# A change to a kernel

A Trainium2 kernel in Tile for eight cores. Each change is traced through the code before it is run; then its result is given, and at the end why.

## The inputs

From the reference program:

~~~python
kernel_name = 'mk_prb_d1_jaxref_r8_ab3586'
~~~

The reference program's inputs, by name, type and shape, before any split over the cores:

~~~text
L0_attn_input_seq_embs: bfloat16 [1, 2048, 256]
L0_attn_Wq: bfloat16 [256, 256]
L0_attn_Wk: bfloat16 [256, 256]
L0_attn_Wv: bfloat16 [256, 256]
L0_ffn_w_ln1: bfloat16 [256]
L0_ffn_wq: bfloat16 [256, 256]
L0_ffn_bq: bfloat16 [256]
L0_ffn_wk: bfloat16 [256, 256]
L0_ffn_bk: bfloat16 [256]
L0_ffn_wv: bfloat16 [256, 256]
L0_ffn_bv: bfloat16 [256]
L0_ffn_wo: bfloat16 [256, 256]
L0_ffn_w_ln2: bfloat16 [256]
L0_ffn_w_router: bfloat16 [256, 8]
L0_ffn_w_gate_e: bfloat16 [8, 256, 176]
L0_ffn_w_up_e: bfloat16 [8, 256, 176]
L0_ffn_w_down_e: bfloat16 [8, 176, 256]
L0_ffn_w_sh_gate: bfloat16 [256, 704]
L0_ffn_w_sh_up: bfloat16 [256, 704]
L0_ffn_w_sh_down: bfloat16 [704, 256]
L0_ffn_w_sh_eg: bfloat16 [256, 1]
~~~

## The kernel

This version passes the check below.

~~~python
import contextlib
import numpy as np
import ml_dtypes
import concourse.bass as bass
from concourse.kernels.custom_comms.mesh import tile_mesh_allgather_device
from concourse import mybir
F32 = mybir.dt.float32
BF = mybir.dt.bfloat16
FH = mybir.dt.float16
I32 = mybir.dt.int32
A = mybir.AluOpType
ACT = mybir.ActivationFunctionType
AX = mybir.AxisListType
RG = [list(range(8))]
EB = 82.0
def input_shard_spec():
    return {}
def _consts():
    inv = 1.0 / 1000000.0 ** (np.arange(0, 16, 2, dtype=np.float64) / 16)
    ang = np.arange(2048, dtype=np.float64)[:, None] * inv[None, :]
    ang = np.concatenate([ang, ang], 1)
    cos, sin = np.cos(ang), np.sin(ang)
    sgn = np.where(np.arange(16) < 8, -1.0, 1.0)[None, :]
    rt = np.concatenate([cos * 0.25, sin * sgn * 0.25, cos, sin * sgn], 1)
    mA = np.zeros((16, 16))
    for dp in range(16):
        for h in range(16):
            if h < 15 - dp:
                mA[dp, h] = -30000.0
    sel9 = np.zeros((9, 17 * 128))
    for c in range(2112):
        sel9[min(c // 176, 8), c] = 1
    ks = np.zeros((128, 132))
    ks[0, [0, 64]] = 1.0
    ks[1, [32, 96]] = 1.0
    ks[:, 128] = 1.002 / 2
    ks[:, 129] = 1.0
    ks[[0, 32, 64, 96], 129] = 0.0
    ks[0:2, 0:128] *= 1.006 / 4
    return dict(
        ks=np.concatenate([np.eye(128), ks], 1).astype(np.float32),
        rt=rt.astype(np.float16),
        ident=np.eye(128).astype(np.float16),
        mA=np.tile(mA.reshape(1, 256), (128, 1)).astype(np.float16),
        sel9=sel9.astype(np.float16),
    )
def kernel(tc, ins, outs):
    nc = tc.nc
    out = outs[0]
    I = {k.replace("L0_ffn_", "").replace("L0_attn_", "a_"): v[tuple([slice(None)] * len(v.shape))] for k, v in ins.items()}
    x = I["a_input_seq_embs"]
    C = {k: nc.inline_tensor(v, name="cst_" + k) for k, v in _consts().items()}
    V, S, G, T, SP = nc.vector, nc.scalar, nc.gpsimd, nc.tensor, nc.sync
    with contextlib.ExitStack() as st:
        st.enter_context(tc.block(schedule_with_timeline_sim=True))
        sb = st.enter_context(tc.sbuf_pool(name="sb", bufs=1))
        wk = st.enter_context(tc.sbuf_pool(name="wk", bufs=2))
        pp = st.enter_context(tc.sbuf_pool(name="pp", bufs=6))
        ps_s = st.enter_context(tc.psum_pool(name="ps_s", bufs=3))
        ps_a = st.enter_context(tc.psum_pool(name="ps_a", bufs=1))
        ps_m = st.enter_context(tc.psum_pool(name="ps_m", bufs=1))
        def t_(shape, dt, name, pool=sb, **k):
            return pool.tile(shape, dt, name=name, **k)
        def psm(dt=F32, n=512):
            return ps_m.tile([128, n], dt, name="m", tag="m")
        def pss(dt=F32, n=512):
            return ps_s.tile([128, 2, n], dt, name="s", tag="s")
        avb = ps_a.tile([128, 512], F32, name="avb")
        av = avb[:, 0:256]
        pid = SP.partition_id()
        xo = t_([128, 2, 256], BF, "xo")
        rt = t_([128, 2, 64], FH, "rt")
        xv = x[0].rearrange("(t n) c -> n t c", t=2)
        SP.dma_start(out=xo[:], in_=xv[bass.ds(pid * 128, 128)])
        rv = C["rt"][:, :].rearrange("(t n) c -> n t c", t=2)
        SP.dma_start(out=rt[:], in_=rv[bass.ds(pid * 128, 128)])
        wst = t_([128, 2, 768], BF, "wst")
        bia = t_([128, 512], BF, "bia")
        def ldw(i, n):
            S.dma_start(out=wst[:, :, 256 * i:256 * i + 256], in_=I[n].rearrange("(t p) c -> p t c", p=128))
        idt = t_([128, 128], FH, "idt")
        S.dma_start(out=idt[:], in_=C["ident"][:, :])
        identh = idt[:]
        wln1 = t_([128, 2], BF, "wln1")
        S.dma_start(out=wln1[:], in_=I["w_ln1"].rearrange("(t p) -> p t", p=128))
        ldw(0, "wq")
        ldw(1, "wk")
        ldw(2, "wv")
        mskA = t_([128, 256], FH, "mskA")
        maskA = mskA[:]
        kst = t_([128, 260], F32, "kst")
        identf, ksel, ksel1 = kst[:, 0:128], kst[0:2, 128:256], kst[:, 257:258]
        S.dma_start(out=kst[:], in_=C["ks"][:, :])
        for i, n in enumerate(["bq", "bk"]):
            SP.dma_start(out=bia[:, 256 * i:256 * i + 256], in_=I[n].unsqueeze(0).to_broadcast([128, 256]))
        SP.dma_start(out=mskA[:], in_=C["mA"][:, :])
        wA = t_([128, 3, 2, 256], BF, "wA")
        for i, n in enumerate(["a_Wq", "a_Wk", "a_Wv"]):
            SP.dma_start(out=wA[:, i, :, :], in_=I[n].rearrange("(t p) c -> p t c", p=128))
        wo = t_([128, 2, 256], BF, "wo")
        SP.dma_start(out=wo[:], in_=I["wo"].rearrange("(s p) c -> p s c", p=128))
        wln2 = t_([128, 2], BF, "wln2")
        SP.dma_start(out=wln2[:], in_=I["w_ln2"].rearrange("(t p) -> p t", p=128))
        wr = t_([128, 2, 9], BF, "wr")
        SP.dma_start(out=wr[:, :, 0:8], in_=I["w_router"].rearrange("(t p) e -> p t e", p=128))
        SP.dma_start(out=wr[:, :, 8:9], in_=I["w_sh_eg"].rearrange("(t p) e -> p t e", p=128))
        bvT = t_([128, 2], BF, "bvT")
        SP.dma_start(out=bvT[:], in_=I["bv"].rearrange("(t p) -> p t", p=128))
        sel9 = t_([9, 17 * 128], FH, "sel9")
        SP.dma_start(out=sel9[:], in_=C["sel9"][:, :])
        qa = [t_([128, 1024], FH, f"qa{t}") for t in range(2)]
        ka = [t_([128, 1024], FH, f"ka{t}") for t in range(2)]
        qf = [t_([128, 1024], FH, f"qf{t}") for t in range(2)]
        vext = [t_([128, 8, 64], BF, f"vext{t}") for t in range(2)]
        vsend = [t_([128, 8, 2, 32], BF, f"vsend{t}") for t in range(2)]
        qkp = [t_([128, 8, 2, 2, 32], FH, f"qkp{t}") for t in range(2)]
        eb = t_([128, 1], F32, "eb")
        for t in range(2):
            V.memset(qkp[t][:], 0.0)
            V.memset(qkp[t][:, :, 1, :, 0:1], -1.0)
            G.memset(vsend[t][:, :, :, 16:32], 0.0)
            G.memset(vsend[t][:, :, :, 16:17], 1.0)
        kbm = [t_([2, 16], F32, f"kbm{t}") for t in range(2)]
        kmat = [t_([128, 8], F32, f"kmat{t}") for t in range(2)]
        kpad = t_([128, 2, 272], FH, "kpad")
        vpad = t_([128, 2, 272], FH, "vpad")
        G.memset(kpad[:], 0.0)
        G.memset(vpad[:], 0.0)
        def rsqrt(y, v, shape, pool):
            V.tensor_scalar(y.bitcast(I32), v.bitcast(I32), -0.5, 1597463007.0, A.mult, A.add)
            a = pool.tile(shape, F32, name="rsa", tag="rsa")
            for _ in range(2):
                V.tensor_tensor(out=a[:], in0=v, in1=y, op=A.mult)
                V.scalar_tensor_tensor(out=a[:], in0=a[:], scalar=-0.5, in1=y, op0=A.mult, op1=A.mult)
                V.scalar_tensor_tensor(out=y, in0=a[:], scalar=1.5, in1=y, op0=A.add, op1=A.mult)
        pwr = t_([128, 1], F32, "pwr")
        G.memset(pwr[:], -0.5)
        s6 = t_([128, 2, 6], F32, "s6")
        mv = t_([128, 2, 2], F32, "mv")
        xc = t_([128, 2, 256], FH, "xc")
        vs = t_([128, 2, 2], F32, "vs")
        sd = t_([128, 2, 2], F32, "sd")
        rr = t_([128, 2, 2], F32, "rr")
        for t in range(2):
            V.bn_stats(s6[:, t, :], xo[:, t, :])
            V.bn_aggr(mv[:, t, :], s6[:, t, :])
            V.tensor_scalar(xc[:, t, :], xo[:, t, :], mv[:, t, 0:1], None, A.subtract)
            V.tensor_scalar(vs[:, t, 0:1], mv[:, t, 1:2], 1.0 + 1e-6, 1e-11, A.mult, A.add)
            V.tensor_scalar(vs[:, t, 1:2], mv[:, t, 1:2], 1e-5, None, A.add)
            S.activation(sd[:, t, :], vs[:, t, :], ACT.Sqrt)
            V.reciprocal(rr[:, t, :], sd[:, t, :])
        w1f = t_([128, 2], F32, "w1f")
        V.tensor_copy(w1f[:], wln1[:])
        w2f = t_([128, 2], F32, "w2f")
        G.tensor_copy(w2f[:], wln2[:])
        hT = t_([128, 2, 2, 128], FH, "hT")
        def project(t):
            pt = pss(FH, 1024)
            for kt in range(2):
                T.transpose(pt[:, kt, 0:128], xc[:, t, 128 * kt:128 * kt + 128], identh)
            for kt in range(2):
                V.tensor_scalar(hT[:, t, kt, :], pt[:, kt, 0:128], w1f[:, kt:kt + 1], None, A.mult)
            pj = pss()
            for x_ in (1, 0):
                for kt in range(2):
                    T.matmul(pj[:, x_, 0:256], lhsT=hT[:, t, kt, :], rhs=wst[:, kt, 256 * x_:256 * x_ + 256],
                             start=kt == 0, stop=kt == 1)
            pv = psm()
            for kt in range(2):
                T.matmul(pv[:, 0:256], lhsT=hT[:, t, kt, :], rhs=wst[:, kt, 512:768], start=kt == 0, stop=kt == 1)
            qk = wk.tile([128, 2, 16, 16], FH, name="qk")
            rtv = rt[:, t, :].rearrange("p (x s e) -> p x s e", x=2, s=2)
            t1 = wk.tile([128, 2, 16, 16], FH, name="t1")
            t2 = wk.tile([128, 2, 16, 16], FH, name="t2")
            sqs = wk.tile([128, 2, 16, 16], F32, name="sqs")
            n2 = wk.tile([128, 2, 16], F32, name="n2")
            for x_ in (1, 0):
                V.scalar_tensor_tensor(out=qk[:, x_].rearrange("p h d -> p (h d)"), in0=pj[:, x_, 0:256], scalar=rr[:, t, 0:1],
                                       in1=bia[:, 256 * x_:256 * x_ + 256], op0=A.mult, op1=A.add)
                S.activation(sqs[:, x_].rearrange("p h d -> p (h d)"), qk[:, x_].rearrange("p h d -> p (h d)"), ACT.Square)
                for hf in range(2):
                    (V, G)[x_].tensor_tensor(out=t2[:, x_, :, 8 * hf:8 * hf + 8], in0=qk[:, x_, :, 8 - 8 * hf:16 - 8 * hf],
                                             in1=rtv[:, x_, 1, 8 * hf:8 * hf + 8].unsqueeze(1).to_broadcast([128, 16, 8]),
                                             op=A.mult)
            V.tensor_tensor(out=t1[:], in0=qk[:], in1=rtv[:, :, 0, :].unsqueeze(2).to_broadcast([128, 2, 16, 16]), op=A.mult)
            kn = wk.tile([128, 16], F32, name="kn")
            qn = qkp[t][:, :, 0, :, 0]
            if t == 0:
                V.tensor_reduce(n2[:, 1, :], sqs[:, 1], axis=AX.X, op=A.add)
                S.activation(kn[:], n2[:, 1, :], ACT.Sqrt)
                V.tensor_reduce(n2[:, 0, :], sqs[:, 0], axis=AX.X, op=A.add)
                S.activation(qn, n2[:, 0, :].rearrange("p (s e) -> p s e", e=2), ACT.Sqrt)
            else:
                for x_ in (1, 0):
                    V.tensor_reduce(n2[:, x_, :], sqs[:, x_], axis=AX.X, op=A.add)
                ny = wk.tile([128, 2, 16], F32, name="ny")
                G.tensor_scalar(ny[:].bitcast(I32), n2[:].bitcast(I32), 0.5, 532487669.0, A.mult, A.add)
                nr = wk.tile([128, 2, 16], F32, name="nr")
                V.reciprocal(nr[:], ny[:])
                G.tensor_tensor(out=nr[:], in0=n2[:], in1=nr[:], op=A.mult)
                G.tensor_tensor(out=ny[:], in0=ny[:], in1=nr[:], op=A.add)
                G.tensor_scalar(kn[:], ny[:, 1, :], 0.5, None, A.mult)
                G.tensor_scalar(qn, ny[:, 0, :].rearrange("p (s e) -> p s e", e=2), 0.5, None, A.mult)
            S.activation(vsend[t][:, :, :, 0:16], pv[:, 0:256].rearrange("p (s h d) -> p s h d", s=8, h=2), ACT.Copy,
                         scale=rr[:, t, 0:1])
            if t == 0:
                warm = t_([128, 1], F32, "warm")
                S.activation(warm[:], n2[:, 0, 0:1], ACT.Exp, scale=0.0)
                V.tensor_scalar(eb[:], warm[:], EB, None, A.mult)
            for x_ in range(2):
                V.tensor_tensor(out=qkp[t][:, :, x_, :, 1:17],
                                in0=t1[:, x_].rearrange("p (s e) d -> p s e d", e=2),
                                in1=t2[:, x_].rearrange("p (s e) d -> p s e d", e=2), op=A.add)
            yield
            kT = pss()[:, 0, :]
            T.transpose(kT[0:16, 0:128], kn[:], identf)
            kmx = wk.tile([16, 1], F32, name="kmx")
            V.tensor_reduce(kmx[:], kT[0:16, 0:128], axis=AX.X, op=A.max)
            pq = psm(FH, 1024)
            for i in range(8):
                T.transpose(pq[:, 128 * i:128 * i + 128], qkp[t][:, i].rearrange("p x e d -> p (x e d)"), identh)
            qkT = t_([128, 8, 128], FH, f"qkT{t}")
            S.activation(qkT[:, 0:4, :].rearrange("p i n -> p (i n)"), pq[:, 0:512], ACT.Copy)
            V.tensor_copy(qkT[:, 4:8, :].rearrange("p i n -> p (i n)"), pq[:, 512:1024])
            with tc.collective(replica_groups=RG, shared_outs=[kbm[t][:, 0:8], qa[t][0:64, :], ka[t][0:64, :], vext[t][:]],
                               sems=3) as cc:
                s0, s1, s2 = cc.sems
                n0 = cc.remote_dma_broadcast_einops(kbm[t][:, 0:8].rearrange("e (r n) -> e r n", n=1), kmx[:], remote_sem=s0,
                                                    rearrange="R (S e) n -> S e R n")
                n = 0
                for x_ in range(2):
                    n += cc.remote_dma_broadcast_einops((qa, ka)[x_][t][0:64, :].rearrange("p (r n) -> p r n", r=8),
                                                        qkT[64 * x_:64 * x_ + 64], remote_sem=s1, rearrange="R p S n -> S p R n")
                n2_ = cc.remote_dma_broadcast_einops(vext[t][:], vsend[t][:].rearrange("p s h f -> p s (h f)"),
                                                     remote_sem=s2, rearrange="R p S f -> S p R f")
                cc.wait_inc(s0, n0, acquire=[kbm[t][:, 0:8]])
                cc.wait_inc(s1, n, acquire=[qa[t][0:64, :], ka[t][0:64, :]])
                cc.wait_inc(s2, n2_, acquire=[vext[t][:]])
            yield
        def shifts(t):
            V.tensor_tensor_scan(kbm[t][:, 8:16], kbm[t][:, 0:8], kbm[t][:, 0:8], kbm[0][:, 15:16] if t else 0.0, A.max, A.max)
            pk = pss()[:, 0, :]
            T.matmul(pk[:, 0:8], lhsT=ksel, rhs=kbm[t][:, 8:16], start=True, stop=True)
            S.activation(kmat[t][:], pk[:, 0:8], ACT.Identity, bias=ksel1)
        wg = t_([128, 2, 2112], BF, "wg")
        wu = t_([128, 2, 2112], BF, "wu")
        wd = t_([128, 17, 256], BF, "wd")
        def load_experts(part):
            def gate(*regions):
                if part:
                    for r_ in regions:
                        G.tensor_copy(r_, vext[part - 1][0:r_.shape[0], 0, 0:1])
            def routed(w, n, kt):
                gate(w[:, kt, 0:1])
                SP.dma_start(out=w[:, kt, 0:1408].rearrange("p (e i) -> p e i", e=8),
                             in_=I[n][:, 128 * kt:128 * kt + 128, :].rearrange("e p i -> p e i"))
            def shared(w, n):
                gate(w[:, 0, 1408:1409])
                SP.dma_start(out=w[:, :, 1408:2112], in_=I[n].rearrange("(t p) i -> p t i", p=128))
            if part == 0:
                routed(wg, "w_gate_e", 0)
                shared(wg, "w_sh_gate")
            elif part == 1:
                routed(wg, "w_gate_e", 1)
                shared(wu, "w_sh_up")
            else:
                routed(wu, "w_up_e", 0)
                routed(wu, "w_up_e", 1)
                gate(wd[:, 0, 0:1], wd[:, 11, 0:1], wd[0:64, 16, 0:1])
                SP.dma_start(out=wd[:, 0:11, :], in_=I["w_down_e"].rearrange("e i h -> (e i) h").rearrange("(t p) h -> p t h", p=128))
                SP.dma_start(out=wd[:, 11:16, :], in_=I["w_sh_down"][0:640, :].rearrange("(t p) h -> p t h", p=128))
                SP.dma_start(out=wd[0:64, 16, :], in_=I["w_sh_down"][640:704, :])
        load_experts(0)
        def prep(c):
            t, lc = c // 2, 512 * (c % 2)
            for b in range(4 * (c % 2), 4 * (c % 2) + 4):
                o, i_, k_ = qf[t][0:64, 128 * b:128 * b + 128], qa[t][0:64, 128 * b:128 * b + 128], kmat[t][0:64, b:b + 1]
                if c == 0 and b < 2:
                    S.activation(o, i_, ACT.Copy, scale=k_)
                else:
                    V.tensor_scalar(o, i_, k_, None, A.mult)
            if c:
                SP.dma_start(out=qf[t][64:128, lc:lc + 512], in_=qf[t][0:64, lc:lc + 512])
            if c % 2 == 0:
                SP.dma_start(out=ka[t][64:128, :], in_=ka[t][0:64, :])
        pcap = t_([128, 128], BF, "pcap")
        G.memset(pcap[:], 3.0e38)
        G.affine_select(out=pcap[:], in_=pcap[:], pattern=[[1, 128]], compare_op=A.is_ge, fill=0.0, base=0,
                        channel_multiplier=-1)
        csend = [t_([128, 8, 2, 32], F32, f"csend{t}") for t in range(2)]
        crecv = [t_([128, 16, 32], F32, f"crecv{t}") for t in range(2)]
        ptiles = {}
        last_p = [None]
        def scores(c, kb):
            t, lc = c // 2, 512 * (c % 2)
            w0 = max(0, kb - 4 * c) * 128
            s = pss()
            for h in range(2):
                g = 32 * (h + 2 * (kb % 2 if 4 * c + kb >= 8 else 0))
                T.matmul(s[:, h, w0:512], lhsT=ka[kb // 8][g:g + 32, 128 * (kb % 8):128 * (kb % 8) + 128],
                         rhs=qf[t][g:g + 32, lc + w0:lc + 512], start=True, stop=True, tile_position=(g, 0))
            return s
        def expo(c, kb, s):
            w0 = max(0, kb - 4 * c) * 128
            p = pp.tile([128, 2, 512], BF, name="p")
            S.activation(p[:, :, w0:512], s[:, :, w0:512], ACT.Exp, bias=eb[:])
            if kb >= 4 * c:
                V.tensor_tensor(out=p[:, :, w0:w0 + 128], in0=p[:, :, w0:w0 + 128],
                                in1=pcap[:].unsqueeze(1).to_broadcast([128, 2, 128]), op=A.min)
            ptiles[c, kb] = p
            last_p[0] = p
        def avm(c, kb):
            b0 = max(0, kb - 4 * c)
            p = ptiles.pop((c, kb))
            for h in range(2):
                for j in range(4):
                    T.matmul(av[32 * j:32 * j + 32, 128 * h + 32 * b0:128 * h + 128].rearrange("p (b i) -> p b i", i=32),
                             lhsT=vext[kb // 8][:, kb % 8, 32 * h:32 * h + 32],
                             rhs=p[:, h, :].rearrange("k (b j i) -> k j b i", j=4, i=32)[:, j, b0:, :],
                             start=kb == 0 and h == 0, stop=kb == 4 * c + 3 and h == 1, tile_position=(0, 32 * j))
            if kb == 4 * c + 3:
                for h in range(2):
                    V.transpose(csend[c // 2][:, 4 * (c % 2):4 * (c % 2) + 4, h, :],
                                av[:, 128 * h:128 * h + 128].rearrange("p (b e) -> p b e", e=32))
                if c % 2 == 1:
                    t = c // 2
                    with tc.collective(replica_groups=RG, shared_outs=[crecv[t][:]], sems=1) as cc:
                        (rs,) = cc.sems
                        n = cc.remote_dma_broadcast_einops(crecv[t][:].rearrange("p (r h) f -> p r (h f)", h=2),
                                                           csend[t][:].rearrange("p s h f -> p s (h f)"),
                                                           remote_sem=rs, rearrange="R p S f -> S p R f")
                        cc.wait_inc(rs, n, acquire=[crecv[t][:]])
        xn = t_([128, 2, 256], F32, "xn")
        xnb = t_([128, 2, 256], FH, "xnb")
        xnT = t_([128, 2, 2, 128], FH, "xnT")
        waT = t_([128, 2, 3, 256], BF, "waT")
        base = t_([128, 2, 256], F32, "base")
        bx = t_([128, 2, 256], F32, "bx")
        xnv = t_([128, 2, 256], F32, "xnv")
        bvr = t_([128, 2, 128], BF, "bvr")
        G.tensor_copy(bvr[:], bvT[:].unsqueeze(2).to_broadcast([128, 2, 128]))
        identb = t_([128, 128], BF, "identb")
        G.tensor_copy(identb[:], identh)
        def prepA():
            for t in range(2):
                V.tensor_scalar(xn[:, t, :], xo[:, t, :], mv[:, t, 0:1], rr[:, t, 1:2], A.subtract, A.mult)
                G.tensor_copy(xnb[:, t, :], xn[:, t, :])
                yield
            for i in range(3):
                pw = psm(BF, 1024)
                pwv = pw[:, 0:512].rearrange("p (k o) -> p k o", k=2)
                for it in range(2):
                    for ot in range(2):
                        T.transpose(pwv[:, it, 128 * ot:128 * ot + 128], wA[:, i, ot, 128 * it:128 * it + 128], identb)
                V.tensor_copy(waT[:, :, i, :].rearrange("p k (d h) -> p k h d", d=16),
                              pwv.rearrange("p k (h d) -> p k h d", h=16))
                yield
            px = psm(FH, 1024)
            pxv = px[:, 0:512].rearrange("p (t k n) -> p t k n", t=2, k=2)
            for t in range(2):
                for kt in range(2):
                    T.transpose(pxv[:, t, kt, :], xnb[:, t, 128 * kt:128 * kt + 128], identh)
            V.tensor_copy(xnT[:], pxv)
            yield
            pb = psm()
            for kt in range(2):
                T.matmul(pb[:, 0:256], lhsT=bvr[:, kt, :], rhs=wo[:, kt, :], start=kt == 0, stop=kt == 1)
            V.tensor_tensor(out=xnv[:], in0=pb[:, 0:256].unsqueeze(1).to_broadcast([128, 2, 256]), in1=xn[:], op=A.add)
            yield
        def win(tl, t, outer, inner, d0, nd):
            b = tl[:, t, :]
            return bass.AP(b.tensor, b.offset + 1 + d0 * outer, [b.ap[0], (outer, nd), (inner, 16), (1, 16)])
        def branchA(t, eng1, eng2):
            qA = wk.tile([128, 256], FH, name="qA")
            for i in range(3):
                if i == 0:
                    pa = psm()
                if i == 2:
                    pa = psm()
                o = pa[:, 256 * (i % 2):256 * (i % 2) + 256]
                for it in range(2):
                    T.matmul(o, lhsT=xnT[:, t, it, :], rhs=waT[:, it, i, :], start=it == 0, stop=it == 1)
                V.tensor_copy((qA[:], kpad[:, t, 16:272], vpad[:, t, 16:272])[i], o)
                yield
            prod = t_([128, 16, 16, 16], FH, "prod", wk)
            hp = t_([128, 8, 16, 16], FH, "hp", wk)
            def products(mk, eng):
                for d0 in range(0, 16, 2):
                    eng.tensor_tensor(out=prod[:, d0:d0 + 2], in0=mk(d0)[0], in1=mk(d0)[1], op=A.mult)
                    if d0 >= 8 and d0 % 4 == 2:
                        V.tensor_tensor(out=hp[:, d0 - 10:d0 - 6], in0=prod[:, d0 - 10:d0 - 6], in1=prod[:, d0 - 2:d0 + 2], op=A.add)
                    if d0 % 4 == 2:
                        yield
            qv = qA[:].rearrange("p (d h) -> p d h", d=16)
            yield from products(lambda d0: (qv[:, d0:d0 + 2].unsqueeze(2).to_broadcast([128, 2, 16, 16]),
                                            win(kpad, t, 16, 1, d0, 2)), eng1)
            hf = hp[:].rearrange("p d a b -> p d (a b)")
            V.tensor_tensor(out=hf[:, 0:4], in0=hf[:, 0:4], in1=hf[:, 4:8], op=A.add)
            V.tensor_tensor(out=hf[:, 0:2], in0=hf[:, 0:2], in1=hf[:, 2:4], op=A.add)
            yield
            sA = wk.tile([128, 256], F32, name="sA")
            V.tensor_tensor(out=sA[:], in0=hf[:, 0], in1=hf[:, 1], op=A.add)
            V.tensor_tensor(out=sA[:], in0=sA[:], in1=maskA, op=A.add)
            mA = wk.tile([128, 16], F32, name="mA")
            pSv = sA[:].rearrange("p (e h) -> p e h", e=16)
            V.tensor_reduce(mA[:], pSv.rearrange("p e h -> p h e"), axis=AX.X, op=A.max)
            dA = wk.tile([128, 16, 16], F32, name="dA")
            V.tensor_tensor(out=dA[:], in0=pSv, in1=mA[:].unsqueeze(1).to_broadcast([128, 16, 16]), op=A.subtract)
            pA = wk.tile([128, 16, 16], FH, name="pA")
            S.activation(pA[:], dA[:], ACT.Exp)
            yield
            lA = wk.tile([128, 16], F32, name="lA")
            V.tensor_reduce(lA[:], pA[:].rearrange("p e h -> p h e"), axis=AX.X, op=A.add)
            rA = wk.tile([128, 16], F32, name="rA")
            V.reciprocal(rA[:], lA[:])
            prod = t_([128, 16, 16, 16], FH, "prod", wk, tag="prod")
            hp = t_([128, 8, 16, 16], FH, "hp", wk, tag="hp")
            yield from products(lambda d0: (pA[:, d0:d0 + 2].unsqueeze(2).to_broadcast([128, 2, 16, 16]),
                                            win(vpad, t, 1, 16, d0, 2)), eng2)
            hf = hp[:].rearrange("p d a b -> p d (a b)")
            V.tensor_tensor(out=hf[:, 0:4], in0=hf[:, 0:4], in1=hf[:, 4:8], op=A.add)
            V.tensor_tensor(out=hf[:, 0:2], in0=hf[:, 0:2], in1=hf[:, 2:4], op=A.add)
            yield
            sO = wk.tile([128, 256], F32, name="sO")
            V.tensor_tensor(out=sO[:], in0=hf[:, 0], in1=hf[:, 1], op=A.add)
            oA = wk.tile([128, 256], F32, name="oA")
            V.tensor_tensor(out=oA[:].rearrange("p (h d) -> p h d", h=16), in0=sO[:].rearrange("p (d h) -> p h d", d=16),
                            in1=rA[:].unsqueeze(2).to_broadcast([128, 16, 16]), op=A.mult)
            G.tensor_tensor(out=bx[:, t, :], in0=oA[:], in1=xo[:, t, :], op=A.add)
            yield
        oall = [t_([128, 8, 256], BF, f"oall{t}") for t in range(2)]
        def tail(t, last):
            rl = wk.tile([128, 16], F32, name="rl")
            V.reciprocal(rl[:], crecv[t][:, :, 16])
            cn = wk.tile([128, 256], FH, name="cn")
            V.tensor_tensor(out=cn[:].rearrange("p (h d) -> p h d", h=16), in0=crecv[t][:, :, 0:16],
                            in1=rl[:].unsqueeze(2).to_broadcast([128, 16, 16]), op=A.mult)
            yield
            pt = psm(FH, 1024)
            for kt in range(2):
                T.transpose(pt[:, 128 * kt:128 * kt + 128], cn[:, 128 * kt:128 * kt + 128], identh)
            cT = wk.tile([128, 2, 128], FH, name="cT")
            V.tensor_copy(cT[:].rearrange("p k n -> p (k n)"), pt[:, 0:256])
            yield
            po = psm()
            for kt in range(2):
                T.matmul(po[:, 0:256], lhsT=cT[:, kt, :], rhs=wo[:, kt, :], start=kt == 0, stop=kt == 1)
            x2 = wk.tile([128, 256], F32, name="x2")
            V.tensor_tensor(out=x2[:], in0=po[:, 0:256], in1=xnv[:, t, :], op=A.add)
            yield
            sq = wk.tile([128, 256], F32, name="sq")
            ss = wk.tile([128, 1], F32, name="ss")
            S.activation(sq[:], x2[:], ACT.Square, accum_out=ss[:])
            V.tensor_scalar(ss[:], ss[:], 1.0 / 256, 1e-6, A.mult, A.add)
            r2 = wk.tile([128, 1], F32, name="r2")
            if last:
                G.tensor_tensor(out=r2[:], in0=ss[:], in1=pwr[:], op=A.pow)
            else:
                rsqrt(r2[:], ss[:], [128, 1], wk)
            h2 = wk.tile([128, 256], FH, name="h2")
            V.tensor_scalar(h2[:], x2[:], r2[:], None, A.mult)
            yield
            ph = psm(FH, 1024)
            for kt in range(2):
                T.transpose(ph[:, 128 * kt:128 * kt + 128], h2[:, 128 * kt:128 * kt + 128], identh)
            h2T = wk.tile([128, 2, 128], FH, name="h2T")
            for kt in range(2):
                V.tensor_scalar(h2T[:, kt, :], ph[:, 128 * kt:128 * kt + 128], w2f[:, kt:kt + 1], None, A.mult)
            yield
            pl = psm()
            for kt in range(2):
                T.matmul(pl[:, 0:9], lhsT=h2T[:, kt, :], rhs=wr[:, kt, :], start=kt == 0, stop=kt == 1)
            lg = wk.tile([128, 9], F32, name="lg")
            V.tensor_copy(lg[:], pl[:, 0:9])
            yield
            t8 = wk.tile([128, 8], F32, name="t8")
            V.max(t8[:], lg[:, 0:8])
            nl1 = wk.tile([128, 1], F32, name="nl1")
            V.tensor_scalar(nl1[:], t8[:, 0:1], -1.0, None, A.mult)
            ee = wk.tile([128, 8], F32, name="ee")
            es = wk.tile([128, 1], F32, name="es")
            th = wk.tile([128, 1], F32, name="th")
            S.activation(th[:], lg[:, 8:9], ACT.Tanh, scale=0.5)
            if last:
                V.tensor_scalar(nl1[:], nl1[:], 0.5, None, A.mult)
                tt = wk.tile([128, 8], F32, name="tt")
                S.activation(tt[:], lg[:, 0:8], ACT.Tanh, bias=nl1[:], scale=0.5)
                t2_ = wk.tile([128, 8], F32, name="t2_")
                V.tensor_scalar(t2_[:], tt[:], -1.0, 1.0, A.mult, A.add)
                V.reciprocal(t2_[:], t2_[:])
                V.scalar_tensor_tensor(out=ee[:], in0=tt[:], scalar=1.0, in1=t2_[:], op0=A.add, op1=A.mult)
                V.tensor_reduce(es[:], ee[:], axis=AX.X, op=A.add)
            else:
                S.activation(ee[:], lg[:, 0:8], ACT.Exp, bias=nl1[:], accum_out=es[:])
            V.reciprocal(es[:], es[:])
            cm9 = wk.tile([128, 9], F32, name="cm9")
            V.scalar_tensor_tensor(out=cm9[:, 0:8], in0=lg[:, 0:8], scalar=t8[:, 1:2], in1=ee[:], op0=A.is_ge, op1=A.mult)
            cmh = wk.tile([128, 9], FH, name="cmh")
            f = 1.0 if last else 0.5
            V.tensor_scalar(cmh[:, 0:8], cm9[:, 0:8], es[:], f, A.mult, A.mult)
            V.tensor_scalar(cmh[:, 8:9], th[:], 0.5 * f, 0.5 * f, A.mult, A.add)
            yield
            pc = psm(FH, 1024)
            T.transpose(pc[0:9, 0:128], cmh[:], identh)
            combT = wk.tile([9, 128], FH, name="combT")
            V.tensor_copy(combT[:], pc[0:9, 0:128])
            yield
            cbs = wk.tile([128, 17, 128], BF, name="cbs")
            act = wk.tile([128, 17, 128], BF, name="act")
            def cbs_group(i0):
                n = min(4, 17 - i0)
                m = 128 if i0 < 16 else 64
                pb = psm()
                for i in range(n):
                    T.matmul(pb[0:m, 128 * i:128 * i + 128], lhsT=sel9[:, 128 * (i0 + i):128 * (i0 + i) + m], rhs=combT[:],
                             start=True, stop=True)
                S.activation(cbs[0:m, i0:i0 + n, :].rearrange("p i n -> p (i n)"), pb[0:m, 0:128 * n], ACT.Copy)
            def gu_group(i0):
                n = min(4, 17 - i0)
                m = 128 if i0 < 16 else 64
                gu = pss()
                pg, pu = gu[:, 0, :], gu[:, 1, :]
                for p_, w in ((pg, wg), (pu, wu)):
                    for i in range(n):
                        for kt in range(2):
                            T.matmul(p_[0:m, 128 * i:128 * i + 128], lhsT=w[:, kt, 128 * (i0 + i):128 * (i0 + i) + m],
                                     rhs=h2T[:, kt, :], start=kt == 0, stop=kt == 1)
                nn = 128 * n
                tv = wk.tile([128, 512], BF, name="tv")
                if last:
                    tu = wk.tile([128, 512], BF, name="tu")
                    S.activation(tu[0:m, 0:nn], pg[0:m, 0:nn], ACT.Silu)
                else:
                    th2 = wk.tile([128, 512], BF, name="th2")
                    S.activation(th2[0:m, 0:nn], pg[0:m, 0:nn], ACT.Tanh, scale=0.5)
                    tu = wk.tile([128, 512], BF, name="tu")
                    V.scalar_tensor_tensor(out=tu[0:m, 0:nn], in0=th2[0:m, 0:nn], scalar=1.0, in1=pg[0:m, 0:nn], op0=A.add, op1=A.mult)
                V.tensor_tensor(out=tv[0:m, 0:nn], in0=tu[0:m, 0:nn], in1=pu[0:m, 0:nn], op=A.mult)
                return tv, nn, m, n
            def act_group(i0, tv, nn, m, n):
                V.tensor_tensor(out=act[0:m, i0:i0 + n, :].rearrange("p i n -> p (i n)"), in0=tv[0:m, 0:nn],
                                in1=cbs[0:m, i0:i0 + n, :].rearrange("p i n -> p (i n)"), op=A.mult)
            py = avb[:, 256:512] if last else None
            def down(i0):
                for it in range(i0, min(i0 + 4, 17)):
                    m = 128 if it < 16 else 64
                    T.matmul(py, lhsT=act[0:m, it, :], rhs=wd[0:m, it, :], start=it == 0, stop=it == 16)
            for i0 in range(0, 17, 4):
                if last:
                    r_ = gu_group(i0)
                    cbs_group(i0)
                else:
                    cbs_group(i0)
                    r_ = gu_group(i0)
                act_group(i0, *r_)
                if last and i0:
                    down(i0 - 4)
                yield
            if last:
                down(16)
            else:
                py = psm()[:, 0:256]
                for i0 in range(0, 17, 4):
                    down(i0)
            G.tensor_tensor(out=base[:, t, :], in0=bx[:, t, :], in1=x2[:], op=A.add)
            og = wk.tile([128, 256], BF, name="og")
            V.tensor_tensor(out=og[:], in0=py, in1=base[:, t, :], op=A.add)
            yield
            tile_mesh_allgather_device(tc, oall[t][:], og[:], "R p f -> S p R f", replica_groups=RG, stream="out")
            SP.dma_start(out=out[0, 1024 * t:1024 * t + 1024, :].rearrange("(r p) f -> p r f", p=128), in_=oall[t][:])
            yield
        dm0 = t_([128, 1], F32, "dm0")
        G.memset(dm0[:], 0.0)
        units = [(c, kb) for c in range(4) for kb in range(4 * c + 4)]
        import itertools
        fill1 = itertools.chain(prepA(), branchA(0, G, G), branchA(1, G, V))
        fill2 = tail(0, False)
        def pump(g, n):
            for _ in range(n):
                if next(g, 0) == 0:
                    break
        p0, p1 = project(0), project(1)
        next(p0)
        next(p0)
        next(p1)
        shifts(0)
        prep(0)
        prev = []
        for u in range(0, len(units), 2):
            pair = units[u:u + 2]
            c, kb = pair[0]
            ss = [scores(*k) for k in pair]
            for k, s in zip(pair, ss):
                expo(*k, s)
            for k in prev:
                avm(*k)
            prev = pair
            if (c, kb) == (0, 0):
                load_experts(1)
                prep(1)
                next(p1)
                pump(fill1, 9)
            if (c, kb) == (0, 2):
                shifts(1)
                prep(2)
                prep(3)
                load_experts(2)
            if c < 2:
                pump(fill1, 2)
            else:
                pump(fill1, 1)
                pump(fill2, 1 if c == 3 else 2 if kb >= 4 else 0)
        for k in prev:
            avm(*k)
        pump(fill1, 100)
        pump(fill2, 100)
        dm = t_([128, 1], F32, "dm")
        S.activation(dm[:], last_p[0][:, 0, 384:385], ACT.Silu)
        for _ in tail(1, True):
            pass
~~~

## The check

Each version is built for the chip and then run in the instruction-level simulator with its race detector on. The run must end, and the outputs must be finite and agree with the reference within bounds. A version can fail by a data race, a semaphore race, a deadlock, NaN or inf, wrong values, a read of memory that it has not written, or a refusal by the build. The simulator fills memory that was never written with NaN and refuses most reads of bytes that still belong to an earlier tile. Tile gives a tile its slot at its first write; tiles of one tag take their slots in the order in which the code first writes them, while other ready work may be reordered; a deadlock over slots is found when the kernel is built.

## Change 1, to the kernel above

~~~diff
--- before.py
+++ after.py
@@ -41,6 +41,7 @@
         ks=np.concatenate([np.eye(128), ks], 1).astype(np.float32),
         rt=rt.astype(np.float16),
         ident=np.eye(128).astype(np.float16),
+        identb=np.eye(128).astype(ml_dtypes.bfloat16),
         mA=np.tile(mA.reshape(1, 256), (128, 1)).astype(np.float16),
         sel9=sel9.astype(np.float16),
     )
@@ -93,10 +94,12 @@
         S.dma_start(out=kst[:], in_=C["ks"][:, :])
         for i, n in enumerate(["bq", "bk"]):
             SP.dma_start(out=bia[:, 256 * i:256 * i + 256], in_=I[n].unsqueeze(0).to_broadcast([128, 256]))
-        SP.dma_start(out=mskA[:], in_=C["mA"][:, :])
+        identb = t_([128, 128], BF, "identb")
+        SP.dma_start(out=identb[:], in_=C["identb"][:, :])
         wA = t_([128, 3, 2, 256], BF, "wA")
         for i, n in enumerate(["a_Wq", "a_Wk", "a_Wv"]):
             SP.dma_start(out=wA[:, i, :, :], in_=I[n].rearrange("(t p) c -> p t c", p=128))
+        SP.dma_start(out=mskA[:], in_=C["mA"][:, :])
         wo = t_([128, 2, 256], BF, "wo")
         SP.dma_start(out=wo[:], in_=I["wo"].rearrange("(s p) c -> p s c", p=128))
         wln2 = t_([128, 2], BF, "wln2")
@@ -339,22 +342,20 @@
         xnv = t_([128, 2, 256], F32, "xnv")
         bvr = t_([128, 2, 128], BF, "bvr")
         G.tensor_copy(bvr[:], bvT[:].unsqueeze(2).to_broadcast([128, 2, 128]))
-        identb = t_([128, 128], BF, "identb")
-        G.tensor_copy(identb[:], identh)
+        qA = [t_([128, 256], FH, f"qA{t}") for t in range(2)]
         def prepA():
             for t in range(2):
                 V.tensor_scalar(xn[:, t, :], xo[:, t, :], mv[:, t, 0:1], rr[:, t, 1:2], A.subtract, A.mult)
                 G.tensor_copy(xnb[:, t, :], xn[:, t, :])
-                yield
+            yield
+            pw = pss(BF, 1024)
             for i in range(3):
-                pw = psm(BF, 1024)
-                pwv = pw[:, 0:512].rearrange("p (k o) -> p k o", k=2)
+                pwv = pw[:, i // 2, 512 * (i % 2):512 * (i % 2) + 512].rearrange("p (k o) -> p k o", k=2)
                 for it in range(2):
                     for ot in range(2):
                         T.transpose(pwv[:, it, 128 * ot:128 * ot + 128], wA[:, i, ot, 128 * it:128 * it + 128], identb)
-                V.tensor_copy(waT[:, :, i, :].rearrange("p k (d h) -> p k h d", d=16),
-                              pwv.rearrange("p k (h d) -> p k h d", h=16))
-                yield
+                S.activation(waT[:, :, i, :].rearrange("p k (d h) -> p k h d", d=16),
+                             pwv.rearrange("p k (h d) -> p k h d", h=16), ACT.Copy)
             px = psm(FH, 1024)
             pxv = px[:, 0:512].rearrange("p (t k n) -> p t k n", t=2, k=2)
             for t in range(2):
@@ -362,26 +363,31 @@
                     T.transpose(pxv[:, t, kt, :], xnb[:, t, 128 * kt:128 * kt + 128], identh)
             V.tensor_copy(xnT[:], pxv)
             yield
+            pa = pss()
+            for i in range(3):
+                o = pa[:, i // 2, 256 * (i % 2):256 * (i % 2) + 256]
+                for it in range(2):
+                    T.matmul(o, lhsT=xnT[:, 0, it, :], rhs=waT[:, it, i, :], start=it == 0, stop=it == 1)
+                S.activation((qA[0][:], kpad[:, 0, 16:272], vpad[:, 0, 16:272])[i], o, ACT.Copy)
+            yield
+        def prepB():
             pb = psm()
             for kt in range(2):
                 T.matmul(pb[:, 0:256], lhsT=bvr[:, kt, :], rhs=wo[:, kt, :], start=kt == 0, stop=kt == 1)
             V.tensor_tensor(out=xnv[:], in0=pb[:, 0:256].unsqueeze(1).to_broadcast([128, 2, 256]), in1=xn[:], op=A.add)
             yield
+            for i in range(3):
+                if i != 1:
+                    pa = psm()
+                o = pa[:, 256 * (i % 2):256 * (i % 2) + 256]
+                for it in range(2):
+                    T.matmul(o, lhsT=xnT[:, 1, it, :], rhs=waT[:, it, i, :], start=it == 0, stop=it == 1)
+                V.tensor_copy((qA[1][:], kpad[:, 1, 16:272], vpad[:, 1, 16:272])[i], o)
+                yield
         def win(tl, t, outer, inner, d0, nd):
             b = tl[:, t, :]
             return bass.AP(b.tensor, b.offset + 1 + d0 * outer, [b.ap[0], (outer, nd), (inner, 16), (1, 16)])
         def branchA(t, eng1, eng2):
-            qA = wk.tile([128, 256], FH, name="qA")
-            for i in range(3):
-                if i == 0:
-                    pa = psm()
-                if i == 2:
-                    pa = psm()
-                o = pa[:, 256 * (i % 2):256 * (i % 2) + 256]
-                for it in range(2):
-                    T.matmul(o, lhsT=xnT[:, t, it, :], rhs=waT[:, it, i, :], start=it == 0, stop=it == 1)
-                V.tensor_copy((qA[:], kpad[:, t, 16:272], vpad[:, t, 16:272])[i], o)
-                yield
             prod = t_([128, 16, 16, 16], FH, "prod", wk)
             hp = t_([128, 8, 16, 16], FH, "hp", wk)
             def products(mk, eng):
@@ -391,7 +397,7 @@
                         V.tensor_tensor(out=hp[:, d0 - 10:d0 - 6], in0=prod[:, d0 - 10:d0 - 6], in1=prod[:, d0 - 2:d0 + 2], op=A.add)
                     if d0 % 4 == 2:
                         yield
-            qv = qA[:].rearrange("p (d h) -> p d h", d=16)
+            qv = qA[t][:].rearrange("p (d h) -> p d h", d=16)
             yield from products(lambda d0: (qv[:, d0:d0 + 2].unsqueeze(2).to_broadcast([128, 2, 16, 16]),
                                             win(kpad, t, 16, 1, d0, 2)), eng1)
             hf = hp[:].rearrange("p d a b -> p d (a b)")
@@ -573,7 +579,9 @@
         G.memset(dm0[:], 0.0)
         units = [(c, kb) for c in range(4) for kb in range(4 * c + 4)]
         import itertools
-        fill1 = itertools.chain(prepA(), branchA(0, G, G), branchA(1, G, V))
+        pA_ = prepA()
+        fill1 = itertools.chain(branchA(0, G, G), branchA(1, G, G))
+        pB_ = prepB()
         fill2 = tail(0, False)
         def pump(g, n):
             for _ in range(n):
@@ -582,9 +590,12 @@
         p0, p1 = project(0), project(1)
         next(p0)
         next(p0)
+        next(pA_)
         next(p1)
+        next(pA_)
         shifts(0)
         prep(0)
+        next(pA_)
         prev = []
         for u in range(0, len(units), 2):
             pair = units[u:u + 2]
@@ -599,22 +610,24 @@
                 load_experts(1)
                 prep(1)
                 next(p1)
-                pump(fill1, 9)
             if (c, kb) == (0, 2):
                 shifts(1)
                 prep(2)
                 prep(3)
                 load_experts(2)
             if c < 2:
-                pump(fill1, 2)
-            else:
-                pump(fill1, 1)
-                pump(fill2, 1 if c == 3 else 2 if kb >= 4 else 0)
+                pump(pB_, 1)
+            pump(fill1, 2 if c < 2 else 1)
+            if c == 2 and kb >= 2:
+                pump(fill2, 2 if kb >= 6 else 1)
         for k in prev:
             avm(*k)
         pump(fill1, 100)
-        pump(fill2, 100)
         dm = t_([128, 1], F32, "dm")
         S.activation(dm[:], last_p[0][:, 0, 384:385], ACT.Silu)
-        for _ in tail(1, True):
-            pass
+        fill3 = tail(1, True)
+        for i in range(8):
+            pump(fill3, 1)
+            pump(fill2, 1)
+        pump(fill2, 100)
+        pump(fill3, 100)
~~~

### Trace

1. The diff, in order.
 - `_consts` gains `identb`, 128x128 bf16, made into an inline DRAM tensor.
 - An SBUF tile `identb` is loaded on the SP queue; the `mskA` load moves behind the `wA` loads.
 - The GpSimd copy that made `identb` goes; `qA` becomes two tiles of pool `sb`, bufs=1, names `qA0`, `qA1`.
 - `prepA`: one yield after the xn loop; weight transposes go into one `pss(BF, 1024)` tile, evacuated by ScalarE; px in tag "m"; then the t=0 projection in a `pss()` tile, evacuated by ScalarE into qA0, kpad and vpad.
 - `prepB`: bias matmul and the t=1 projection, tag "m", evacuated by VectorE.
 - `branchA` loses its projection and reads `qA[t]`; the second branch's eng2 changes from V to G.
 - The driver steps `pA_` three times, `pB_` inside the loop, changes the `fill2` rate, and interleaves `fill3` (tail 1) with `fill2` (tail 0).

2. Constant and load. `ml_dtypes` is imported. `C` takes every `_consts` key, so `C["identb"]` is bf16 [128,128], equal in dtype to the tile, and a plain SP copy needs no cast. `T.transpose(..., identb)` received the tile object before as well, and `wA` and output are both BF. `mskA` is written before `maskA` is read in `branchA`. Closed.

3. PSUM size of `pw`. `pss(BF, 1024)` is [128,2,1024] bf16, 4096 bytes per partition: two banks, the same as `pss()` at 2x512x4. ps_s is 3 slots x 2 banks = 6, plus avb and m, 8 banks. For i=0: half 0, columns 0:512; i=1: half 0, columns 512:1024; i=2: half 1, columns 0:512. Each transpose of 128 bf16 columns (256 bytes) lies within one bank. The skill's PSUM page says a 1- or 2-byte transpose clears the bank's written bits but only bits, and overwrites; i=1 therefore leaves i=0's data. ScalarE reading i=0 while TensorE writes i=1 in bank 0 would collide, but Tile's bank tracker serialises two engines on one bank within a tensor. Closed.

4. ScalarE operand shapes. The output `waT[:, :, i, :].rearrange("p k (d h) -> p k h d", d=16)` is [128,2,16,16]; the input is [128,2,16,16]. That is a partition dim plus three free dims, which the earlier VectorE copy had too. ScalarE in the passing code already takes [128,8,2,16] in the vsend write, also partition plus three. PSUM read of bf16 is legal at an element-aligned address. Copy without a scale is used for cbs. Closed.

5. The `pa` accumulation in `prepA`. i=0 writes half 0, 0:256 (bank 0); i=1 half 0, 256:512 (bank 0); i=2 half 1 (bank 1). The groups run start at it=0, stop at it=1, sequentially, so when i=1's start clears bank 0's bits, i=0's group is already complete. Data stays for ScalarE. Each column range is 256 fp32. Closed.

6. Who writes before reads, and when?
 - First `next(pA_)`, after two steps of p0: xn, xnb. It reads `mv` and `rr`, written earlier for both t.
 - Second `next(pA_)`, after `next(p1)`: it continues from `yield` through pw, px, `xnT`, and yields.
 - Third, after `prep(0)`: the `pa` block, then yields.
 `xn` etc. are defined before. `prepA` is a generator whose names resolve at run: `qA`, `kpad`, `vpad` exist. All of pA_ is thereby run; after the third yield nothing remains. `kpad` is zeroed by G.memset early, before the writes. `bvr` is written by G before `prepB`. Closed.

7. Does a `qA` name clash? `branchA` reads `qA[t][:]`; the inner `mA` and `pA` are local there. `pA_`, `pB_` are distinct. In the list comprehension the tag comes from the name `qA0`/`qA1`, distinct as `qa{t}` is from `qA{t}`: "qa0" and "qA0" differ by case. Is that treated as one name? Python strings differ; `kbm`/`mA` style already mixes `wA`, `wk`. SBUF growth: the two [128,256] FH tiles in wk (bufs 2, 1024 bytes) become two in sb, 1024 bytes. No growth.

8. Does `prepB` finish before `branchA(1)` reads `qA[1]`? `pump(pB_, 1)` runs once per pair for c<2. Units: c=0 has 4 kb, 2 pairs; c=1 has 8 kb, 4 pairs: 6 pumps. `prepB` has four yields: xnv, then i=0,1,2. Pair 4 completes it. `fill1` is pumped 2 per pair for 6 pairs = 12 steps. `branchA` yields: products 4 times (d0=2,6,10,14), one, one after the exp, 4 again, one, one: 12. So branchA(0) ends at pair 6 and branchA(1) starts in c=2. By then prepB is complete. `xnv` is written in pair 1, before tail reads it. Closed.

9. `pa` in `prepB`: at i=0 a psm, i=1 reuses it, i=2 a new psm. Between yields, could another tag "m" tile be first written? With bufs=1, i=0 and i=1 hold `pa` across a yield. Interleaved code between those pumps: `pump(fill1)` is branchA(0), which no longer uses PSUM; `next(p1)` uses psm but comes in pair 1 before `pump(pB_)`; the pair-2 block has `shifts(1)`, which uses pss. fill2 starts at c=2. Thus no m tile intervenes. And `next(p1)` in pair 1 allocates pq, evacuated within. Before: second `next(p0)` pq; `next(pA_)` px after `next(p1)` pv, whose read is the vsend activation in that same step. Closed.

10. Slots of tag "s". kT, pj, pw, `pa`, pk, scores: each is released after its own reads within one step. In `project(1)`'s first step pt and pj are read there. The pair's two scores tiles are read by expo. No tile is held over a later one. Closed.

11. fill2 timing. It is pumped in c=2 from kb>=2: pairs kb=2,4 one each, kb=6,8,10 two each: 8 steps. tail(0) reads `crecv[0]`, produced by the collective in `avm(1, 7)`, called when prev is pair (1,6),(1,7), that is in iteration (2,0). kb=2 comes later. Closed. The 8 yields of tail: cn, cT, x2, h2, h2T, lg, cmh, combT. So after c=2, tail(0) stops after combT; nothing in c=3.

12. The interleave. fill3 pumps 8 steps to combT of tail 1, while fill2 steps from cbs groups. wk has bufs=2, tags by name. Order per i: fill3 step, then fill2 step. fill2 remaining yields: 5 groups, og, out: 7, then exhaustion in the 8th. Which tiles stay live across? tail 0 holds x2, h2T, combT, cbs, act; x2 of tail 1 takes the second slot. Each has one tile per tail, two slots. cbs/act of tail 0 are first written at fill2's ninth step, tail 1's later. tu, tv, th2 are read in their own step. The generator's `py` for tail 0 uses psm in the step after the fifth group: psm, five down groups, og read, all in one step. Psm tiles elsewhere are read in the same step: cbs `pb` too. Closed.

13. Does tail 1's `py = avb[:, 256:512]` conflict with av? Down for tail 1 starts after all `avm`, and within avb Tile orders by tensor. Tail 0 does not use it. Its start clears bits on the whole bank when av is finished. In tail 1, start to stop spans gu matmuls in other banks. Closed.

14. Collective order: tail 0's allgather `stream="out"` comes at fill2's 7th step, tail 1's in `pump(fill3, 100)`. Same code order on all cores, and, for these two, before. `oall` differ per t. The crecv[1] collective is in the final `avm`, ahead of fill3. Closed.

15. Activation tables: tail 0's Tanh after `dm`'s Silu only changes loads; the build places a load where a function needs it. eng2=G on FH SBUF operands: GpSimd multiply, as branchA(0) already does; no PSUM. `pA` is SBUF. Closed.

16. ScalarE writes `kpad[:, 0, 16:272]`, and `win` reads offset 1+ from 0 to 1+240+15+15=271; columns 0:16 come from the memset. VectorE's t=1 write is disjoint. Closed.

17. No place fails in the trace. The riskiest new access is `prepB`'s `pa` in the one-slot tag "m", held across a yield; it closes because `branchA` has lost its `psm()` and fill2 begins at `c == 2 and kb >= 2`. The forecast is a pass, with residual doubt on tail interleaving.

Verdict before the run: it passes the check (chance of passing: 85 in 100).

### Result

The version passed the check.

## Why change 1 passed

A near version read memory that it had not written, or went out of bounds:

~~~text
concourse.bass_interp.WorkerFailure: Worker process crashed during simulation: 1 (exit code 1), 2 (exit code 1), 3 (exit code 1), 4 (exit code 1), 5 (exit code 1), 6 (exit code 1), 7 (exit code 1), 8 (exit code 1)
Worker 1 raised RuntimeError: Attempt to read data for sbuf tensor xnv_226 (id: 64) accessed memory that's uninitialized
(The other workers' errors are in this exception's `raised`, and on stderr.)
~~~

From that version to this one:

~~~diff
--- before.py
+++ after.py
@@ -581,5 +581,6 @@
         import itertools
         pA_ = prepA()
-        fill1 = itertools.chain(branchA(0, G, G), prepB(), branchA(1, G, G))
+        fill1 = itertools.chain(branchA(0, G, G), branchA(1, G, G))
+        pB_ = prepB()
         fill2 = tail(0, False)
         def pump(g, n):
@@ -615,5 +616,7 @@
                 prep(3)
                 load_experts(2)
-            pump(fill1, 1)
+            if c < 2:
+                pump(pB_, 1)
+            pump(fill1, 2 if c < 2 else 1)
             if c == 2 and kb >= 2:
                 pump(fill2, 2 if kb >= 6 else 1)
~~~

The check passes. The order most easily broken is `xnv`: tail(0) reads it in its third step (`in1=xnv[:, t, :]`), and `prepB` is its only writer. Program order decides: Tile can make a read wait only for a write the code has already issued.

In the passing version `pump(pB_, 1)` runs for every pair with c < 2, so `xnv` is written in pair 1. fill2 first steps at c = 2, kb = 2 (pair 8) and reads `xnv` at kb = 6 (pair 10).

The near version chained `prepB()` behind `branchA(0, G, G)`, which yields 12 times, and called `pump(fill1, 1)`. `xnv` would then be written only in step 13 (pair 13, the first of c = 3), while fill2 reads it in pair 10 as before. The message names this read: `xnv_226` accessed memory that's uninitialized.

The separate `pB_` also finishes `qA[1]`, `kpad` and `vpad` for t=1 in pair 4, before `branchA(1)` starts in c = 2. The rule comes from the code and the message.

On a chip. No chip run of this version is shown, and a pass in the simulator leaves that open.

The trace in hindsight. The forecast was right. Step 8 decided it: `prepB` is done after four pumps and `xnv` is written in pair 1; its 12 yields and 6 pairs recount correctly. Step 10 is false in "No tile is held over a later one": `ss = [scores(*k) for k in pair]` keeps the first score tile until `expo`, while the second is written, so two of three slots are live. Step 14 is false in "fill2's 7th step": the allgather is in tail(0)'s 15th step, the 7th of the interleaved loop. Neither alters the verdict. The pass settles step 17's doubt over interleaving the tails.

To carry over. When generators that issue kernel code are split, chained or pumped at a new rate, count yields to find the iteration where each shared tile is first written, and compare it with the iteration where another generator first reads it.
